# A change to a kernel

A Trainium2 kernel in Tile. Each change is traced through the code before it is run; then its result is given, and at the end why.

## The reference

~~~python
import numpy as np
import jax
import jax.numpy as jnp
def _softmax(x, axis=-1):
    return jax.nn.softmax(x, axis=axis)
def _gelu(x):
    return jax.nn.gelu(x, approximate=True)
def _silu(x):
    return jax.nn.silu(x)
def _sigmoid(x):
    return jax.nn.sigmoid(x)
def _layernorm(x, axis=-1, eps=1e-05):
    m = jnp.mean(x, axis=axis, keepdims=True)
    v = jnp.var(x, axis=axis, keepdims=True)
    return (x - m) / jnp.sqrt(v + eps)
def _scatter_add(tgt, idx, src, axis=0):
    return tgt.at[idx].add(src)
def _segment_sum(src, seg, n):
    return jax.ops.segment_sum(src, seg, n)
kernel_name = 'mk_xattn_seq_d1_seqx_r4_bc1146'
def setup_inputs(seed: int=0):
    np.random.seed(seed)
    _w = jnp.asarray
    def _rec_inputs():
        import jax
        import jax.numpy as jnp
        _rk = jax.random.key(seed)
        x = -0.0003929 + 0.9999 * jax.random.normal(jax.random.fold_in(_rk, 1), (32, 112, 512), jnp.float32)
        _lenS = 112 - jax.random.randint(jax.random.fold_in(_rk, 7), (32,), 0, max(1, 112 // 4) + 1, jnp.int32)
        _lenS2 = 375 - jax.random.randint(jax.random.fold_in(_rk, 8), (32,), 0, max(1, 375 // 4) + 1, jnp.int32)
        _ctx_2048P = jax.random.normal(jax.random.fold_in(_rk, 11), (32, 16, 512), jnp.float32)
        _ctx_2048c = jax.random.dirichlet(jax.random.fold_in(_rk, 511), 0.3 * jnp.ones((16,), jnp.float32), (32, 375))
        _ctx_2048t = jnp.einsum('bsk,bkd->bsd', _ctx_2048c, _ctx_2048P)
        _ctx_2048t = _ctx_2048t * jax.lax.rsqrt(jnp.mean(jnp.square(_ctx_2048t)) + 1e-12) * 0.953939
        ctx_2048 = -8.57375e-05 + 0.999917 * (_ctx_2048t + 0.3 * jax.random.normal(jax.random.fold_in(_rk, 611), (32, 375, 512), jnp.float32))
        _validS = jnp.arange(112)[None, :] < _lenS[:, None]
        _validS2 = jnp.arange(375)[None, :] < _lenS2[:, None]
        _causal = jnp.tril(jnp.ones((112, 112), dtype=bool))
        mask_BxS2_bf1 = jnp.ones((32, 375), dtype=bool)
        return (x, ctx_2048, mask_BxS2_bf1)
    x, ctx_2048, mask_BxS2_bf1 = _rec_inputs()
    def _L0_xattn_setup():
        import jax, jax.numpy as jnp
        import numpy as np
        HIDDEN = 512
        HEADS = 16
        HEAD_DIM = HIDDEN // HEADS
        LN_EPS = 1e-05
        GATE_INIT = 0.5
        def _layer_norm(x, gamma, beta):
            mu = jnp.mean(x, axis=-1, keepdims=True)
            var = jnp.mean(jnp.square(x - mu), axis=-1, keepdims=True)
            return (x - mu) * jax.lax.rsqrt(var + LN_EPS) * gamma + beta
        key = jax.random.key(seed)
        ks = jax.random.split(key, 8)
        B, T_TEXT, T_AUDIO = (4, 512, 375)
        s = 0.02
        return {'hidden_states': jax.random.normal(ks[0], (B, T_TEXT, HIDDEN), jnp.float32), 'audio_kv': jax.random.normal(ks[1], (B, T_AUDIO, HIDDEN), jnp.float32), 'audio_attention_mask': jnp.ones((B, T_AUDIO), dtype=bool), 'Wq': jax.random.normal(ks[2], (HIDDEN, HIDDEN), jnp.float32) * s, 'Wk': jax.random.normal(ks[3], (HIDDEN, HIDDEN), jnp.float32) * s, 'Wv': jax.random.normal(ks[4], (HIDDEN, HIDDEN), jnp.float32) * s, 'Wo': jax.random.normal(ks[5], (HIDDEN, HIDDEN), jnp.float32) * s, 'ln_gamma': jnp.ones((HIDDEN,), jnp.float32), 'ln_beta': jnp.zeros((HIDDEN,), jnp.float32), 'gate': jnp.array([GATE_INIT], jnp.float32)}
    _L0_xattn_all = _L0_xattn_setup()
    _L0_xattn_in = {k: v for k, v in _L0_xattn_all.items() if k in ('Wq', 'Wk', 'Wv', 'Wo', 'ln_gamma', 'ln_beta', 'gate')}
    del _L0_xattn_all
    return {'x': x, 'ctx_2048': ctx_2048, 'mask_BxS2_bf1': mask_BxS2_bf1, 'L0_xattn_Wq': _L0_xattn_in['Wq'], 'L0_xattn_Wk': _L0_xattn_in['Wk'], 'L0_xattn_Wv': _L0_xattn_in['Wv'], 'L0_xattn_Wo': _L0_xattn_in['Wo'], 'L0_xattn_ln_gamma': _L0_xattn_in['ln_gamma'], 'L0_xattn_ln_beta': _L0_xattn_in['ln_beta'], 'L0_xattn_gate': _L0_xattn_in['gate']}
def reference(x, ctx_2048, mask_BxS2_bf1, L0_xattn_Wq, L0_xattn_Wk, L0_xattn_Wv, L0_xattn_Wo, L0_xattn_ln_gamma, L0_xattn_ln_beta, L0_xattn_gate):
    import jax
    import jax.numpy as jnp
    def _L0_xattn_ref(hidden_states, audio_kv, audio_attention_mask, Wq, Wk, Wv, Wo, ln_gamma, ln_beta, gate):
        import jax, jax.numpy as jnp
        import numpy as np
        HIDDEN = 512
        HEADS = 16
        HEAD_DIM = HIDDEN // HEADS
        LN_EPS = 1e-05
        GATE_INIT = 0.5
        def _layer_norm(x, gamma, beta):
            mu = jnp.mean(x, axis=-1, keepdims=True)
            var = jnp.mean(jnp.square(x - mu), axis=-1, keepdims=True)
            return (x - mu) * jax.lax.rsqrt(var + LN_EPS) * gamma + beta
        B, Tt, D = hidden_states.shape
        Ta = audio_kv.shape[1]
        scale = HEAD_DIM ** (-0.5)
        a = _layer_norm(audio_kv, ln_gamma, ln_beta)
        Q = (hidden_states @ Wq.T).reshape(B, Tt, HEADS, HEAD_DIM).transpose(0, 2, 1, 3)
        K = (a @ Wk.T).reshape(B, Ta, HEADS, HEAD_DIM).transpose(0, 2, 1, 3)
        V = (a @ Wv.T).reshape(B, Ta, HEADS, HEAD_DIM).transpose(0, 2, 1, 3)
        scores = jnp.einsum('bhtd,bhsd->bhts', Q, K) * scale
        mask = audio_attention_mask[:, None, None, :]
        scores = jnp.where(mask, scores, jnp.float32(-jnp.inf))
        attn = jax.nn.softmax(scores, axis=-1)
        out = jnp.einsum('bhts,bhsd->bhtd', attn, V)
        out = out.transpose(0, 2, 1, 3).reshape(B, Tt, D)
        out = out @ Wo.T
        return hidden_states + jnp.tanh(gate) * out
    x = _L0_xattn_ref(x, ctx_2048, mask_BxS2_bf1, L0_xattn_Wq, L0_xattn_Wk, L0_xattn_Wv, L0_xattn_Wo, L0_xattn_ln_gamma, L0_xattn_ln_beta, L0_xattn_gate)
    return x
_drawn_inputs = setup_inputs
def setup_inputs(seed=0):
    import zlib
    import numpy as np
    out = dict(_drawn_inputs(seed))
    spreads = {'L0_xattn_ln_gamma': (1.0, 0.6), 'L0_xattn_ln_beta': (0.0, 0.8)}
    factors = {'L0_xattn_Wq': 8.0, 'L0_xattn_Wk': 8.0}
    for name, (base, spread) in spreads.items():
        noise = np.random.default_rng([zlib.crc32(name.encode()), seed]).standard_normal(out[name].shape)
        drawn = base * np.exp(spread * noise) if base else spread * noise
        out[name] = jnp.asarray(drawn.astype(out[name].dtype))
    for name, factor in factors.items():
        out[name] = (out[name] * factor).astype(out[name].dtype)
    return out
~~~

## The kernel

This version passes the check below.

~~~python
import heapq
import math
from contextlib import ExitStack
import concourse.bass as bass
import concourse.tile as tile
from concourse import mybir
from concourse.masks import make_identity
from concourse._compat import with_exitstack
F32 = mybir.dt.float32
F32R = mybir.dt.float32r
F16 = mybir.dt.float16
U32 = mybir.dt.uint32
AF = mybir.ActivationFunctionType
ALU = mybir.AluOpType
AX = mybir.AxisListType
PSUM = bass.MemoryType.PSUM
G = 4
H = 16
HD = 32
KT = 4
NC3 = 3
CP = 125
NAT = 9
CW = CP
NS = NC3 * CW
KP = NS + 3
VP = 2 * HD + 2
BIG = 32768.0
EXP_MASK = 0x7F800000
LOG_TOP = 12.0 * math.log(2.0)
EPS = 1e-5
SQRT_D = math.sqrt(512.0)
X_TOP = 4096.0
WQ_TOP = 32.0
WO_TOP = 4096.0
Q_DOWN = 1.0 / 8192.0
@with_exitstack
def xattn_kernel(
    ctx: ExitStack,
    tc: tile.TileContext,
    x: bass.AP,
    cx: bass.AP,
    mask: bass.AP,
    wq: bass.AP,
    wk: bass.AP,
    wv: bass.AP,
    wo: bass.AP,
    gamma: bass.AP,
    beta: bass.AP,
    gate: bass.AP,
    out: bass.AP,
):
    nc = tc.nc
    B, NQ, D = x.shape
    NG = B // G
    GQ = G * NQ
    AW = GQ + 16
    keep = ctx.enter_context(tc.tile_pool(name="keep", bufs=1))
    ps_pj = ctx.enter_context(tc.tile_pool(name="ps_pj", bufs=3, space=PSUM))
    ps_qk = ctx.enter_context(tc.tile_pool(name="ps_qk", bufs=2, space=PSUM))
    ps_mx = ctx.enter_context(tc.tile_pool(name="ps_mx", bufs=2, space=PSUM))
    ps_av = ctx.enter_context(tc.tile_pool(name="ps_av", bufs=1, space=PSUM))
    def kt(shape, dt, name):
        return keep.tile(shape, dt, name=name, tag=name)
    seq = [0]
    queue = []
    clock = [0.0]
    def put(pos, fn, *a):
        seq[0] += 1
        heapq.heappush(queue, (pos, seq[0], fn, a))
    def later(delay, fn, *a):
        put(clock[0] + delay, fn, *a)
    def drain():
        while queue:
            pos, _, fn, a = heapq.heappop(queue)
            clock[0] = pos
            fn(*a)
    def nm(s):
        seq[0] += 1
        return f"{s}_{seq[0]}"
    def bank():
        return ps_pj.tile([128, 512], F32, name=nm("pj"), tag="pj")
    ident = kt([128, 128], F32, "ident")
    wT = {}
    for w in "kvqo":
        wT[w] = (kt([128, KT, D], F16, f"w{w}h"), kt([128, KT, D], F16, f"w{w}l"))
    bk = kt([128, KT], F32, "bk")
    bv = kt([128, KT], F32, "bv")
    bvr = kt([128, D], F32, "bvr")
    qc = kt([128, 1], F32, "qc")
    x16 = tuple(kt([128, G * D], F16, f"x16{i}") for i in range(2))
    o16 = tuple(kt([128, D], F16, f"o16{i}") for i in range(2))
    tg = kt([128, 1], F32, "tg")
    mbias = kt([128, NC3, B], F32, "mbias")
    mrow = kt([B, KP], F16, "mrow")
    kst_all = kt([128, 2, H, KP], F16, "kst")
    qst_all = kt([128, 2, G, H, NQ], F16, "qst")
    vct_all = kt([128, 2, NC3, H, VP], F16, "vct")
    at_all = kt([128, 2, NAT, AW], F16, "at")
    kst = [kst_all[:, i] for i in range(2)]
    qst = [qst_all[:, i // G, i % G] for i in range(2 * G)]
    vct = [vct_all[:, i] for i in range(2)]
    ath = [at_all[:, 0, i] for i in range(NAT)]
    atl = [at_all[:, 1, i] for i in range(NAT)]
    xh = tuple(kt([128, NC3 * D], F16, f"xh{i}") for i in range(2))
    aT_all = kt([128, 2, 2, NC3, KT, 128], F16, "aT")
    aT = [[aT_all[:, b, i] for i in range(2)] for b in range(2)]
    khi = kt([128, KT, KP], F16, "khi")
    klo = kt([128, KT, KP], F16, "klo")
    x_pool = ctx.enter_context(tc.tile_pool(name="x_pool", bufs=1))
    cx_pool = ctx.enter_context(tc.tile_pool(name="cx_pool", bufs=2))
    def load_ctx(b):
        t = cx_pool.tile([128, NC3, D], F32, name=nm("cx"), tag="cx")
        src = cx[b].rearrange("(p c) f -> p c f", c=NC3)
        nc.sync.dma_start(out=t[0:112], in_=src[0:112])
        nc.sync.dma_start(out=t[112:CP], in_=src[112:CP])
        return t
    st = {}
    def load_next(b):
        st["cx", b] = load_ctx(b)
    w_pool = ctx.enter_context(tc.tile_pool(name="w_pool", bufs=2))
    xt_pool = ctx.enter_context(tc.tile_pool(name="xt_pool", bufs=1))
    q_pool = ctx.enter_context(tc.tile_pool(name="q_pool", bufs=2))
    mhalf = kt([128, NC3], F32, "mhalf")
    half = kt([128, KT], F32, "half")
    def ln(b, gap=1.2, lag=2.0, lo_eng=None, turn_at=16.8):
        lo_eng = lo_eng or nc.gpsimd
        t = st["cx", b]
        s6 = w_pool.tile([128, NC3, 6], F32, name=nm("s6"), tag="s6")
        mv = w_pool.tile([128, NC3, 2], F32, name=nm("mv"), tag="mv")
        rs = w_pool.tile([128, NC3], F32, name=nm("rs"), tag="rs")
        ve = w_pool.tile([128, NC3], F32, name=nm("ve"), tag="ve")
        def stats(c):
            ins = nc.vector.bn_stats(out=s6[:CP, c], in_=t[:CP, c])
            if b in (1, 2):
                tc.keep_in_program_order(ins)
            nc.vector.bn_aggr(out=mv[:CP, c], in_=s6[:CP, c])
        def rstd():
            nc.gpsimd.tensor_scalar(out=ve[:CP], in0=mv[:CP, :, 1], scalar1=EPS, scalar2=None, op0=ALU.add)
            nc.gpsimd.tensor_tensor(rs[:CP], ve[:CP], mhalf[:CP], op=ALU.pow)
        def norm(c):
            nc.vector.tensor_scalar(
                out=t[:CP, c],
                in0=t[:CP, c],
                scalar1=mv[:CP, c, 0:1],
                scalar2=rs[:CP, c : c + 1],
                op0=ALU.subtract,
                op1=ALU.mult,
            )
        def hi(c):
            nc.vector.tensor_copy(xh[0][:CP, D * c : D * c + D], t[:CP, c])
        def lo(c):
            lo_eng.tensor_tensor(
                xh[1][:CP, D * c : D * c + D], t[:CP, c], xh[0][:CP, D * c : D * c + D], op=ALU.subtract
            )
        def turn_over(i):
            nc.sync.dma_start(
                out=aT[b % 2][i].rearrange("p c k s -> p (c k) s"), in_=xh[i], transpose=True
            )
        for c in range(NC3):
            later(gap * c, stats, c)
            later(gap * (c + 3) + lag, norm, c)
            later(gap * (c + 3) + lag + 0.1, hi, c)
            later(gap * (c + 3) + lag + 0.2, lo, c)
        later(gap * 2 + 0.1, rstd)
        later(turn_at, turn_over, 0)
        later(turn_at + 1.6, turn_over, 1)
    def split3(p, lhs, rhs, data_left=True):
        pairs = ((0, 0), (0, 1), (1, 0)) if data_left else ((0, 0), (1, 0), (0, 1))
        fns = []
        for i, (a, b) in enumerate(pairs):
            for k in range(KT):
                first, last = i == 0 and k == 0, i == 2 and k == KT - 1
                fns.append((lhs(a, k), rhs(b, k), first, last))
        for l, r, f, s in fns:
            nc.tensor.matmul(p, l, r, start=f, stop=s)
    def k_proj(b, m):
        p = bank()
        a = aT[b % 2]
        split3(
            p[:, :NS].rearrange("p (c s) -> p c s", c=NC3),
            lambda i, k: wT["k"][i][:, k, 128 * m : 128 * m + 128],
            lambda i, k: a[i][:, :, k, 0:CP],
            data_left=False,
        )
        pv, hi, lo, bi = p[:, :NS], khi[:, m, 0:NS], klo[:, m, 0:NS], bk[:, m : m + 1]
        later(2.0, lambda: nc.scalar.activation(hi, pv, AF.Identity, bias=bi))
        later(
            2.8,
            lambda: nc.vector.scalar_tensor_tensor(
                out=lo, in0=pv, scalar=bi, in1=hi, op0=ALU.add, op1=ALU.subtract
            ),
        )
    def q_load(g):
        t = x_pool.tile([128, G, D], F32, name=nm("x"), tag="x")
        nc.sync.dma_start(out=t[:NQ], in_=x[G * g : G * g + G].rearrange("b q f -> q b f"))
        st["x", g] = t
    def over(t, off, n=KT):
        d = "a b c d e"[: 2 * len(t.shape) - 3]
        f = t.rearrange(f"p {d} -> p ({d})")
        return f[:, off : off + 2 * n * D].bitcast(F32).rearrange("p (m i) -> p m i", m=n)
    nat = {
        "k": over(qst_all, 0),
        "q": over(kst_all, H * KP),
        "v": over(vct_all, 2 * NC3 * H * VP - 2 * KT * D),
        "o": over(at_all, 0),
    }
    def load_perm(t, w):
        for j in range(4):
            nc.sync.dma_start(
                out=t[32 * j : 32 * j + 32],
                in_=w[128 * j : 128 * j + 128].rearrange("(m d) i -> d m i", d=HD),
            )
    def load_nat(t, w):
        nc.sync.dma_start(out=t, in_=w.rearrange("(m p) i -> p m i", p=128))
    def spread_max(dst, col):
        p = ps_av.tile([128, 512], F32, name=nm("sp"), tag="av")
        n = col.shape[0]
        nc.tensor.matmul(p[:, :n], col.broadcast_to([n, 128]), ident[:n, :n], start=True, stop=True)
        later(0.5, lambda: nc.vector.tensor_reduce(out=dst, in_=p[:, :n], axis=AX.X, op=ALU.max))
    def pow2(dst, src):
        nc.vector.tensor_scalar(
            out=dst.bitcast(U32), in0=src.bitcast(U32), scalar1=EXP_MASK, scalar2=None, op0=ALU.bitwise_and
        )
    def k_stack(b, j):
        t = kst[b % 2]
        if j == 0:
            nc.sync.dma_start(out=t[96:97], in_=mrow[b : b + 1].unsqueeze(1).broadcast_to([1, H, KP]))
        for r, s in ((0, khi), (64, khi), (32, klo)):
            nc.sync.dma_start(out=t[r : r + 32, 4 * j : 4 * j + 4], in_=s[32 * j : 32 * j + 32])
    def v_proj(b, c):
        p = bank()
        a = aT[b % 2]
        split3(
            p,
            lambda i, k: a[i][:, c, k],
            lambda i, k: wT["v"][i][:, k],
        )
        v = vct[b % 2]
        pv = p[:CP].rearrange("p (h d) -> p h d", h=H)
        hi, lo = v[:CP, c, :, 0:HD], v[:CP, c, :, HD + 1 : VP - 1]
        later(2.7, lambda: nc.scalar.copy(hi, pv))
        later(3.5, lambda: nc.vector.tensor_tensor(lo, pv, hi, op=ALU.subtract))
    def q_scale(g, lag=2.5, gap=0.9):
        t = st["x", g]
        ax = w_pool.tile([128, G + 1], F32, name=nm("ax"), tag="ax")
        d = w_pool.tile([128, 1], F32, name=nm("d"), tag="d")
        p2 = w_pool.tile([128, 1], F32, name=nm("p2"), tag="p2")
        sc = q_pool.tile([128, 1], F32, name=nm("sc"), tag="sc", bufs=3)
        st["sc", g] = sc
        xT = tuple(xt_pool.tile([128, G, KT, NQ], F16, name=nm("xT"), tag=f"xT{i}") for i in range(2))
        st["xT", g] = xT
        st["q", g] = tuple(q_pool.tile([128, G, KT, NQ], F16, name=nm("q"), tag=f"q{i}", bufs=1) for i in range(2))
        def top(i):
            nc.vector.tensor_reduce(
                out=ax[:NQ, i : i + 1], in_=t[:NQ, i], axis=AX.X, op=ALU.max, apply_absolute_value=True
            )
        def tops():
            nc.vector.tensor_reduce(out=ax[:NQ, G : G + 1], in_=ax[:NQ, 0:G], axis=AX.X, op=ALU.max)
            spread_max(d, ax[:NQ, G : G + 1])
        def fin():
            nc.vector.tensor_scalar(out=d, in0=d, scalar1=1e-30, scalar2=None, op0=ALU.max)
            pow2(p2, d)
            nc.vector.tensor_scalar(out=d, in0=p2, scalar1=1.0 / X_TOP, scalar2=None, op0=ALU.mult)
            nc.vector.reciprocal(d, d)
            nc.vector.tensor_scalar(out=sc, in0=p2, scalar1=qc, scalar2=None, op0=ALU.mult)
        def hi(i):
            nc.scalar.activation(x16[0][:NQ, D * i : D * i + D], t[:NQ, i], AF.Copy, scale=d[:NQ])
        def lo(i):
            nc.vector.scalar_tensor_tensor(
                out=x16[1][:NQ, D * i : D * i + D],
                in0=t[:NQ, i],
                scalar=d[:NQ],
                in1=x16[0][:NQ, D * i : D * i + D],
                op0=ALU.mult,
                op1=ALU.subtract,
            )
        def turn_over(i):
            nc.sync.dma_start(
                out=xT[i].rearrange("p b k q -> p (b k) q"), in_=x16[i][:NQ], transpose=True
            )
        for i in range(G):
            later(0.6 * i, top, i)
            later(lag + 1.6 + gap * i, hi, i)
            later(lag + 1.6 + gap * (i + 1), lo, i)
        later(lag, tops)
        later(lag + 0.9, fin)
        later(lag + 1.7 + 4 * gap, turn_over, 0)
        later(lag + 1.7 + 5 * gap, turn_over, 1)
    def q_proj(g, m):
        p = bank()
        xT = st["xT", g]
        pv = p[:, :GQ].rearrange("p (b q) -> p b q", b=G)
        split3(
            pv,
            lambda i, k: wT["q"][i][:, k, 128 * m : 128 * m + 128],
            lambda i, k: xT[i][:, :, k],
            data_left=False,
        )
        hi, lo = st["q", g]
        later(2.4, lambda: nc.scalar.activation(hi[:, :, m], pv, AF.Copy, scale=Q_DOWN))
        later(
            3.2,
            lambda: nc.vector.scalar_tensor_tensor(
                out=lo[:, :, m], in0=pv, scalar=Q_DOWN, in1=hi[:, :, m], op0=ALU.mult, op1=ALU.subtract
            ),
        )
    def q_stack(g, j, r):
        src = st["q", g][r == 64]
        t = qst_all[r : r + 32, g % 2, :, 4 * j : 4 * j + 4]
        nc.sync.dma_start(out=t, in_=src[32 * j : 32 * j + 32])
    def max_head(b, h):
        if h == 0:
            st["M", b] = w_pool.tile([128, H], F32, name=nm("M"), tag="M")
        p = ps_mx.tile([128, 512], F32, name=nm("mx"), tag="mx")
        nc.tensor.matmul(p[:NQ, :NS], qst[b % (2 * G)][:97, h], kst[b % 2][:97, h, 0:NS], start=True, stop=True)
        m = st["M", b][:NQ, h : h + 1]
        later(0.3, lambda: nc.vector.tensor_reduce(out=m, in_=p[:NQ, :NS], axis=AX.X, op=ALU.max))
    def max_rows(b):
        p = bank()
        nc.tensor.transpose(p[:H, :NQ], st["M", b][:NQ], ident[:NQ, :NQ])
        mm = w_pool.tile([H, 2, NQ], F16, name=nm("mm"), tag="mm")
        t = qst[b % (2 * G)]
        def rows():
            nc.vector.tensor_scalar(out=mm[:, 0], in0=p[:H, :NQ], scalar1=-1.0 / BIG, scalar2=None, op0=ALU.mult)
            nc.vector.scalar_tensor_tensor(
                out=mm[:, 1], in0=mm[:, 0], scalar=-BIG, in1=p[:H, :NQ], op0=ALU.mult, op1=ALU.subtract
            )
            for r in range(2):
                nc.sync.dma_start(out=t[97 + r : 98 + r], in_=mm[:, r])
        later(0.3, rows)
    def at_slot(b, g, c):
        return (3 * (4 * b + g) + c) % NAT
    def qk(b, g, c):
        p = ps_qk.tile([128, 512], F32, name=nm("qk"), tag="qk")
        k, q = kst[b % 2], qst[b % (2 * G)]
        for i in range(4):
            h = 4 * g + i
            nc.tensor.matmul(
                p[:, NQ * i : NQ * i + NQ], k[:99, h, CW * c : CW * c + 128], q[:99, h], start=True, stop=True
            )
        s = at_slot(b, g, c)
        e = e_pool.tile([128, D], F32, name=nm("e"), tag="e")
        sc = st["sc", b // G][:CP]
        bi = mbias[:CP, c, b : b + 1]
        hi, lo = ath[s][:CP, :GQ], atl[s][:CP, :GQ]
        later(0.3, lambda: nc.scalar.activation(e[:CP, :GQ], p[:CP, :GQ], AF.Exp, bias=bi, scale=sc))
        later(0.9, lambda: nc.scalar.copy(hi, e[:CP, :GQ]))
        later(1.7, lambda: nc.gpsimd.tensor_tensor(lo, e[:CP, :GQ], hi, op=ALU.subtract))
    def av(b, g):
        if g == 0:
            st["o", b] = o_pool.tile([128, H, HD], F32, name=nm("o"), tag="o")
        p = ps_av.tile([128, 512], F32, name=nm("av"), tag="av")
        p = p[:, : 4 * VP].rearrange("p (i v) -> p i v", i=4)
        v = vct[b % 2]
        for i in range(4):
            h = 4 * g + i
            for c in range(NC3):
                s = at_slot(b, g, c)
                nc.tensor.matmul(
                    p[:, i, 0 : VP - 1], ath[s][:CP, NQ * i : NQ * i + 128], v[:CP, c, h, 0 : VP - 1],
                    start=c == 0, stop=False, skip_group_check=True,
                )
            for c in range(NC3):
                s = at_slot(b, g, c)
                nc.tensor.matmul(
                    p[:, i, 0 : HD + 1], atl[s][:CP, NQ * i : NQ * i + 128], v[:CP, c, h, 0 : HD + 1],
                    start=False, stop=c == 2, skip_group_check=True,
                )
        t = w_pool.tile([128, 4, HD], F32, name=nm("t"), tag="t")
        u = w_pool.tile([128, 4, HD], F32, name=nm("u"), tag="u", bufs=1)
        r = w_pool.tile([128, 4, 1], F32, name=nm("r"), tag="r")
        o = st["o", b][:NQ, 4 * g : 4 * g + 4]
        def evac():
            nc.vector.reciprocal(r[:NQ], p[:NQ, :, HD : HD + 1])
            nc.vector.tensor_tensor(u[:NQ], p[:NQ, :, 0:HD], t[:NQ], op=ALU.add)
            nc.vector.tensor_tensor(o, u[:NQ], r[:NQ].broadcast_to([NQ, 4, HD]), op=ALU.mult)
        later(0.8, lambda: nc.scalar.copy(t[:NQ], p[:NQ, :, HD + 1 : VP - 1]))
        later(1.3, evac)
    def o_trans(b):
        xf = w_pool.tile([128, D], F32, name=nm("xf"), tag="xf")
        nc.sync.dma_start(out=xf[:NQ], in_=x[b])
        st["xf", b] = xf
        o = st["o", b].rearrange("p h d -> p (h d)")[:NQ]
        hi, lo = o16[0][:NQ], o16[1][:NQ]
        oT = tuple(o_pool.tile([128, KT, NQ], F16, name=nm("oT"), tag=f"oT{i}", bufs=2) for i in range(2))
        st["oT", b] = oT
        def turn_over(i):
            nc.sync.dma_start(out=oT[i], in_=(hi, lo)[i], transpose=True)
        nc.gpsimd.tensor_tensor(o, o, bvr[:NQ], op=ALU.add)
        later(0.6, lambda: nc.scalar.copy(hi, o))
        later(1.2, lambda: nc.vector.tensor_tensor(lo, o, hi, op=ALU.subtract))
        later(1.3, turn_over, 0)
        later(1.9, turn_over, 1)
    def o_proj(b):
        p = bank()
        oT = st["oT", b]
        split3(p[:NQ], lambda i, k: oT[i][:, k], lambda i, k: wT["o"][i][:, k])
        xf = st["xf", b]
        def fin():
            nc.vector.scalar_tensor_tensor(
                out=xf[:NQ], in0=p[:NQ], scalar=tg[:NQ], in1=xf[:NQ], op0=ALU.mult, op1=ALU.add
            )
            nc.sync.dma_start(out=out[b], in_=xf[:NQ])
        later(2.8, fin)
    e_pool = ctx.enter_context(tc.tile_pool(name="e_pool", bufs=3))
    with tc.tile_pool(name="prep", bufs=1) as prep:
        bb = over(at_all, 2 * KT * D, 1)[:, 0]
        g4 = prep.tile([2 * KT, 128], F32, name="g4")
        gT = prep.tile([128, 2 * KT], F32, name="gT")
        gmx = prep.tile([128, 1], F32, name="gmx")
        mk = prep.tile([B, CP * NC3], mybir.dt.uint8, name="mk")
        mf = prep.tile([B, NC3, CW], F32, name="mf")
        gt = prep.tile([128, 1], F32, name="gt")
        rbig = prep.tile([1, KP], F16, name="rbig")
        rone = prep.tile([1, KP], F16, name="rone")
        def small(name, n=KT):
            return prep.tile([128, n], F32, name=name)
        ss = {w: small(f"ss_{w}") for w in "kqv"}
        rn = {w: small(f"rn_{w}") for w in "kqv"}
        up = {w: small(f"up_{w}") for w in "kv"}
        dn = {w: small(f"dn_{w}") for w in "kv"}
        gm = small("gm", 1)
        bm = small("bm", 1)
        ones = small("ones", 1)
        sb = small("sb")
        dno = small("dno")
        dnq = small("dnq")
        rq = small("rq", 1)
        om = small("om", 2)
        bias = {"k": bk, "v": bv}
        def norm_a(w, m, sq):
            nc.scalar.activation(sq, nat[w][:, m], AF.Square, accum_out=ss[w][:, m : m + 1])
        def norm_v(w, m, sq):
            nc.vector.scalar_tensor_tensor(
                out=sq, in0=nat[w][:, m], scalar=1.0, in1=nat[w][:, m], op0=ALU.mult, op1=ALU.mult,
                accum_out=ss[w][:, m : m + 1],
            )
        def norms(w):
            nc.gpsimd.tensor_scalar(out=ss[w], in0=ss[w], scalar1=1e-30, scalar2=None, op0=ALU.max)
            nc.gpsimd.tensor_tensor(rn[w], ss[w], half, op=ALU.pow)
        def dot(w, m):
            t = e_pool.tile([128, D], F32, name=nm("dot"), tag="e")
            nc.gpsimd.tensor_tensor(t, nat[w][:, m], bb, op=ALU.mult)
            later(4.0, lambda: nc.scalar.activation(t, t, AF.Copy, accum_out=bias[w][:, m : m + 1]))
        def dot_v(w, m):
            nc.vector.scalar_tensor_tensor(
                out=sq[1], in0=nat[w][:, m], scalar=1.0, in1=bb, op0=ALU.mult, op1=ALU.mult,
                accum_out=bias[w][:, m : m + 1],
            )
        def factors(w):
            nc.vector.tensor_scalar(out=rn[w], in0=rn[w], scalar1=gmx, scalar2=1e-30, op0=ALU.mult, op1=ALU.max)
            pow2(dn[w], rn[w])
            nc.vector.tensor_scalar(out=dn[w], in0=dn[w], scalar1=1.0 / 1024.0, scalar2=None, op0=ALU.mult)
            nc.vector.reciprocal(up[w], dn[w])
        def scale_v(w, m, by):
            nc.vector.tensor_scalar(
                out=nat[w][:, m], in0=nat[w][:, m], scalar1=by[:, m : m + 1], scalar2=None, op0=ALU.mult
            )
        def scale_a(w, m, by):
            nc.scalar.activation(nat[w][:, m], nat[w][:, m], AF.Copy, scale=by[:, m : m + 1])
        def turn_raw(w, k, rows):
            hi, lo = wT[w][0][:, k], wT[w][1][:, k]
            p = bank()
            for m in range(KT):
                nc.tensor.transpose(p[:, 128 * m : 128 * m + 128], nat[w][:, m, 128 * k : 128 * k + 128], ident)
            s = rows[:, k : k + 1]
            t = e_pool.tile([128, D], F32, name=nm("raw"), tag="e")
            later(0.5, lambda: nc.scalar.activation(t, p, AF.Copy, scale=s))
            later(1.0, lambda: nc.scalar.activation(hi, p, AF.Copy, scale=s))
            later(1.6, lambda: nc.gpsimd.tensor_tensor(lo, t, hi, op=ALU.subtract))
        def turn(w, k, rows=None):
            hi, lo = wT[w][0][:, k], wT[w][1][:, k]
            p = bank()
            for m in range(KT):
                nc.tensor.transpose(p[:, 128 * m : 128 * m + 128], nat[w][:, m, 128 * k : 128 * k + 128], ident)
            if rows is None:
                later(0.5, lambda: nc.scalar.copy(hi, p))
                later(1.1, lambda: nc.vector.tensor_tensor(lo, p, hi, op=ALU.subtract))
            else:
                s = rows[:, k : k + 1]
                later(0.5, lambda: nc.scalar.activation(hi, p, AF.Copy, scale=s))
                later(
                    1.1,
                    lambda: nc.vector.scalar_tensor_tensor(
                        out=lo, in0=p, scalar=s, in1=hi, op0=ALU.mult, op1=ALU.subtract
                    ),
                )
        def gamma_cols():
            p = bank()
            nc.tensor.transpose(p[:, : 2 * KT], g4, ident[: 2 * KT, : 2 * KT])
            nc.vector.tensor_copy(gT, p[:, : 2 * KT])
            nc.vector.tensor_reduce(out=gm, in_=gT[:, :KT], axis=AX.X, op=ALU.max, apply_absolute_value=True)
            nc.vector.scalar_tensor_tensor(
                out=sb, in0=gT[:, KT:], scalar=1.0, in1=gT[:, KT:], op0=ALU.mult, op1=ALU.mult, accum_out=bm
            )
            q = bank()
            nc.tensor.matmul(q[:, :128], gm.broadcast_to([128, 128]), ident, start=True, stop=True)
            nc.tensor.matmul(q[:, 128:129], bm.broadcast_to([128, 128]), ones, start=True, stop=True)
            def total():
                nc.vector.tensor_reduce(out=gmx, in_=q[:, :128], axis=AX.X, op=ALU.max)
                nc.vector.tensor_scalar(out=bm, in0=q[:, 128:129], scalar1=1e-30, scalar2=None, op0=ALU.max)
                nc.gpsimd.tensor_tensor(bm, bm, half[:, 0:1], op=ALU.pow)
                nc.vector.scalar_tensor_tensor(
                    out=gmx, in0=gmx, scalar=SQRT_D, in1=bm, op0=ALU.mult, op1=ALU.add
                )
            later(0.5, total)
        def q_bound():
            nc.vector.tensor_tensor(rn["q"], rn["q"], dn["k"], op=ALU.mult)
            nc.vector.tensor_reduce(out=rq, in_=rn["q"], axis=AX.X, op=ALU.max)
            spread_max(rq, rq)
            def fin():
                pow2(rq, rq)
                nc.vector.tensor_scalar(
                    out=qc, in0=rq, scalar1=1.0 / (WQ_TOP * X_TOP * Q_DOWN * math.sqrt(HD)), scalar2=None, op0=ALU.mult
                )
                nc.vector.tensor_scalar(out=rq, in0=rq, scalar1=1.0 / WQ_TOP, scalar2=None, op0=ALU.mult)
                nc.vector.reciprocal(rq, rq)
                nc.vector.tensor_scalar(out=dnq, in0=dn["k"], scalar1=rq, scalar2=None, op0=ALU.mult)
            later(0.6, fin)
        def o_bound():
            nc.vector.tensor_reduce(
                out=om[:, 0:1], in_=nat["o"].rearrange("p m i -> p (m i)"), axis=AX.X, op=ALU.max,
                apply_absolute_value=True,
            )
            nc.vector.tensor_reduce(out=om[:, 1:2], in_=dn["v"], axis=AX.X, op=ALU.max)
            spread_max(om[:, 0:1], om[:, 0:1])
            def second():
                spread_max(om[:, 1:2], om[:, 1:2])
            def fin():
                nc.vector.tensor_scalar(
                    out=om[:, 0:1], in0=om[:, 0:1], scalar1=1e-30, scalar2=om[:, 1:2], op0=ALU.max, op1=ALU.mult
                )
                pow2(om[:, 1:2], om[:, 0:1])
                nc.vector.tensor_scalar(out=om[:, 0:1], in0=om[:, 1:2], scalar1=1.0 / WO_TOP, scalar2=None, op0=ALU.mult)
                nc.vector.tensor_tensor(tg, tg, om[:, 0:1], op=ALU.mult)
                nc.vector.reciprocal(om[:, 0:1], om[:, 0:1])
                nc.vector.tensor_scalar(out=dno, in0=dn["v"], scalar1=om[:, 0:1], scalar2=None, op0=ALU.mult)
            later(0.7, second)
            later(1.4, fin)
        def bias_rows():
            p = bank()
            for k in range(KT):
                nc.tensor.matmul(
                    p[:, 128 * k : 128 * k + 128], bv[:, k : k + 1].broadcast_to([128, 128]), ident, start=True, stop=True
                )
            nc.vector.tensor_copy(bvr, p)
        def masks():
            nc.vector.tensor_copy(mf, mk.rearrange("b (p c) -> b c p", c=NC3))
            nc.vector.memset(mrow, 0.0)
            nc.vector.tensor_scalar(
                out=mrow[:, 0:NS].rearrange("b (c p) -> b c p", c=NC3),
                in0=mf,
                scalar1=BIG,
                scalar2=-BIG,
                op0=ALU.mult,
                op1=ALU.add,
            )
            p = bank()
            for c in range(NC3):
                nc.tensor.transpose(p[:CW, c * B : c * B + B], mf[:, c], ident[:B, :B])
            nc.vector.tensor_scalar(
                out=mbias[:CW],
                in0=p[:CW, : NC3 * B].rearrange("p (c b) -> p c b", c=NC3),
                scalar1=1e30,
                scalar2=-1e30,
                op0=ALU.mult,
                op1=ALU.add,
            )
            nc.vector.tensor_scalar(out=mbias[:CW], in0=mbias[:CW], scalar1=LOG_TOP, scalar2=None, op0=ALU.add)
        def const_rows():
            for i in range(2):
                t = qst_all[96:97, i].rearrange("p b h q -> p (b h) q")
                nc.sync.dma_start(out=t, in_=rbig[:, 0:NQ].unsqueeze(1).broadcast_to([1, G * H, NQ]))
            for t in kst:
                nc.sync.dma_start(out=t[97:98], in_=rbig.unsqueeze(1).broadcast_to([1, H, KP]))
                nc.sync.dma_start(out=t[98:99], in_=rone.unsqueeze(1).broadcast_to([1, H, KP]))
        def pads():
            nc.gpsimd.memset(khi[:, :, NS:KP], 0.0)
            nc.gpsimd.memset(klo[:, :, NS:KP], 0.0)
            nc.gpsimd.memset(vct_all[:, :, :, :, HD : HD + 1], 1.0)
        with tc.manual_schedule():
            make_identity(nc, ident)
            nc.gpsimd.memset(half, 0.5)
            nc.gpsimd.memset(ones, 1.0)
            nc.gpsimd.memset(mhalf, -0.5)
            for i in range(2):
                nc.gpsimd.memset(xh[i][96:128], 0.0)
            nc.gpsimd.memset(rbig, BIG)
            nc.gpsimd.memset(rone, 1.0)
            nc.scalar.activation(tg, half[:, 0:1], AF.Exp)
            nc.sync.dma_start(out=g4[:KT], in_=gamma.rearrange("(k p) -> k p", p=128))
            nc.sync.dma_start(out=g4[KT:], in_=beta.rearrange("(k p) -> k p", p=128))
            load_next(0)
            load_perm(nat["k"], wk)
            nc.sync.dma_start(out=bb, in_=beta.partition_broadcast(128))
            load_perm(nat["q"], wq)
            q_load(0)
            nc.sync.dma_start(out=mk, in_=mask)
            nc.sync.dma_start(out=gt, in_=gate.partition_broadcast(128))
            load_nat(nat["v"], wv)
            if B > 1:
                load_next(1)
            load_nat(nat["o"], wo)
            sq = [ps_qk.tile([128, D], F32, name=nm("sq"), tag="qk") for _ in range(2)]
            def warm(n):
                p = ps_mx.tile([128, 512], F32, name=nm("warm"), tag="mx")
                for _ in range(n):
                    nc.tensor.matmul(p[:, :128], ident, ident, start=True, stop=True)
            put(3.5, gamma_cols)
            put(5.0, ln, 0, 0.7, 1.2, nc.vector, 5.4)
            put(5.1, warm, 12)
            for m in range(3):
                put(8.7 + 0.65 * m, norm_a, "k", m, sq[0])
            put(9.7, norm_v, "k", 3, sq[1])
            put(10.8, norms, "k")
            for m in range(3):
                put(10.3 + 0.6 * m, dot_v, "k", m)
            put(12.1, factors, "k")
            put(12.7, scale_v, "k", 0, up["k"])
            put(12.7, scale_a, "k", 1, up["k"])
            put(13.1, scale_v, "k", 2, up["k"])
            put(13.3, scale_a, "k", 3, up["k"])
            put(12.4, warm, 6)
            for k in range(KT):
                put(13.9 + 0.5 * k, turn, "k", k, gT)
            put(17.9, dot_v, "k", 3)
            put(18.5, lambda: nc.vector.tensor_tensor(bk, bk, up["k"], op=ALU.mult))
            for m in range(KT):
                put(16.9 + 1.95 * m, k_proj, 0, m)
                put(20.2 + 0.4 * m, scale_v, "q", m, dnq)
                put(15.0 + 0.65 * m, norm_a, "q", m, sq[0])
                put(17.5 + 1.2 * m, dot, "v", m)
            put(20.3, q_scale, 0, 3.0)
            put(18.0, norms, "q")
            put(19.0, q_bound)
            put(21.6, turn, "q", 0)
            put(22.65, turn, "q", 1)
            put(23.1, turn, "q", 2)
            put(24.65, turn, "q", 3)
            put(26.0, const_rows)
            for m in range(KT):
                put(30.5 + 2.3 * m, q_proj, 0, m)
                put(25.6 + 0.65 * m, norm_a, "v", m, sq[1])
                put(29.7 + 0.4 * m, scale_v, "v", m, up["v"])
            put(28.0, norms, "v")
            put(29.0, factors, "v")
            put(31.3, lambda: nc.vector.tensor_tensor(bv, bv, up["v"], op=ALU.mult))
            for k in range(KT):
                put((31.15, 31.2, 33.45, 33.5)[k], turn, "v", k, gT)
            put(34.0, pads)
            drain()
        masks()
        nc.scalar.activation(tg, gt, AF.Tanh)
        o_bound()
        drain()
        for k in range(KT):
            turn_raw("o", k, dno)
            drain()
        bias_rows()
        drain()
        nc.gpsimd.memset(at_all[:, :, :, GQ:AW], 0.0)
        drain()
    o_pool = ctx.enter_context(tc.tile_pool(name="o_pool", bufs=1))
    if NG > 1:
        q_load(1)
    if B > 2:
        load_next(2)
    ctx.enter_context(tc.manual_schedule(engines={mybir.EngineType.SP}))
    L = 30.4
    LN_AT, LOAD_AT, OT_AT, OP_AT = 17.0, 5.2, 22.0, 29.5
    for t in range(B):
        z = t * L
        if t:
            for m in range(KT):
                put(z + 2.57 * m, k_proj, t, m)
        f = z if t else -10.0
        for j in range(4):
            put(f + 12.0 + 2.0 * j, k_stack, t, j)
        if t % G == 0:
            for j in range(4):
                for i in range(3):
                    put(f + 1.0 + 0.5 * (3 * j + i), q_stack, t // G, j, 32 * i)
        for c in range(NC3):
            put(f + 10.3 + 4.1 * c, v_proj, t, c)
        for h in range(H):
            put(z + 17.0 + 1.55 * h, max_head, t, h)
        put(z + 42.2, max_rows, t)
        if t == 0 and B > 1:
            put(-9.0, ln, 1)
        if t + 2 < B:
            put(z + LN_AT, ln, t + 2)
        if t + 3 < B:
            put(z + LOAD_AT, load_next, t + 3)
        g, r = divmod(t, G)
        g += 1
        if g < NG:
            if r == 0:
                put(z + 0.3, q_scale, g)
            if r == 1 and g + 1 < NG:
                put(z + 23.1, q_load, g + 1)
            put(z + 26.3, q_proj, g, r)
        for hg in range(4):
            for c in range(NC3):
                put(z + 46.0 + 2.0 * (3 * hg + c), qk, t, hg, c)
            put(z + 46.0 + 6.0 * hg + 7.6, av, t, hg)
        put(z + 2 * L + OT_AT, o_trans, t)
        put(z + 2 * L + OP_AT, o_proj, t)
    drain()
_INS = (
    "x",
    "ctx_2048",
    "mask_BxS2_bf1",
    "L0_xattn_Wq",
    "L0_xattn_Wk",
    "L0_xattn_Wv",
    "L0_xattn_Wo",
    "L0_xattn_ln_gamma",
    "L0_xattn_ln_beta",
    "L0_xattn_gate",
)
def kernel(**inputs):
    import numpy as _np
    import concourse.bacc as _bacc
    from concourse.bass_utils import run_bass_kernel_spmd as _run
    nc = _bacc.Bacc("TRN2", target_bir_lowering=False, num_devices=1)
    arrays, args = {}, []
    for name in _INS:
        a = _np.ascontiguousarray(inputs[name])
        if a.dtype == _np.bool_:
            a = a.view(_np.uint8)
        arrays[f"in_{name}_dram"] = a
        args.append(nc.dram_tensor(f"in_{name}_dram", a.shape, mybir.dt.from_np(a.dtype), kind="ExternalInput").ap())
    shape = tuple(inputs["x"].shape)
    args.append(nc.dram_tensor("out_0_dram", shape, F32, kind="ExternalOutput").ap())
    with tile.TileContext(nc, schedule_with_timeline_sim=True) as tc:
        xattn_kernel(tc, *args)
    r = _run(nc, [arrays], core_ids=[0])
    return r.results[0]["out_0_dram"]
~~~

## The check

Each version is built for the chip and then run in the instruction-level simulator with its race detector on. The run must end, and the outputs must be finite and agree with the reference within bounds. A version can fail by a data race, a semaphore race, a deadlock, NaN or inf, wrong values, a read of memory that it has not written, or a refusal by the build. The simulator fills memory that was never written with NaN and refuses most reads of bytes that still belong to an earlier tile. Tile gives a tile its slot at its first write; tiles of one tag take their slots in the order in which the code first writes them, while other ready work may be reordered; a deadlock over slots is found when the kernel is built.

## Change 1, to the kernel above

~~~diff
--- before.py
+++ after.py
@@ -20,7 +20,7 @@
 KT = 4
 NC3 = 3
 CP = 125
-NAT = 9
+NAT = 6
 CW = CP
 NS = NC3 * CW
 KP = NS + 3
@@ -93,11 +93,11 @@
     tg = kt([128, 1], F32, "tg")
     mbias = kt([128, NC3, B], F32, "mbias")
     mrow = kt([B, KP], F16, "mrow")
-    kst_all = kt([128, 2, H, KP], F16, "kst")
+    kst_all = kt([128, 3, H, KP], F16, "kst")
     qst_all = kt([128, 2, G, H, NQ], F16, "qst")
     vct_all = kt([128, 2, NC3, H, VP], F16, "vct")
     at_all = kt([128, 2, NAT, AW], F16, "at")
-    kst = [kst_all[:, i] for i in range(2)]
+    kst = [kst_all[:, i] for i in range(3)]
     qst = [qst_all[:, i // G, i % G] for i in range(2 * G)]
     vct = [vct_all[:, i] for i in range(2)]
     ath = [at_all[:, 0, i] for i in range(NAT)]
@@ -105,8 +105,7 @@
     xh = tuple(kt([128, NC3 * D], F16, f"xh{i}") for i in range(2))
     aT_all = kt([128, 2, 2, NC3, KT, 128], F16, "aT")
     aT = [[aT_all[:, b, i] for i in range(2)] for b in range(2)]
-    khi = kt([128, KT, KP], F16, "khi")
-    klo = kt([128, KT, KP], F16, "klo")
+    khl = kt([128, 2, KT, KP], F16, "khl")
     x_pool = ctx.enter_context(tc.tile_pool(name="x_pool", bufs=1))
     cx_pool = ctx.enter_context(tc.tile_pool(name="cx_pool", bufs=2))
     def load_ctx(b):
@@ -123,8 +122,11 @@
     q_pool = ctx.enter_context(tc.tile_pool(name="q_pool", bufs=2))
     mhalf = kt([128, NC3], F32, "mhalf")
     half = kt([128, KT], F32, "half")
-    def ln(b, gap=1.2, lag=2.0, lo_eng=None, turn_at=16.8):
+    LN_FAST = (0.7, 3.3, 3.3, 3.4, 0.7, 5.4, 7.0)
+    LN_SLOW = (3.0, 11.0, 11.7, 12.4, 4.0, 26.0, 27.7)
+    def ln(b, at=LN_SLOW, lo_eng=None):
         lo_eng = lo_eng or nc.gpsimd
+        gap, norm_at, hi_at, lo_at, step, t0_at, t1_at = at
         t = st["cx", b]
         s6 = w_pool.tile([128, NC3, 6], F32, name=nm("s6"), tag="s6")
         mv = w_pool.tile([128, NC3, 2], F32, name=nm("mv"), tag="mv")
@@ -159,12 +161,12 @@
             )
         for c in range(NC3):
             later(gap * c, stats, c)
-            later(gap * (c + 3) + lag, norm, c)
-            later(gap * (c + 3) + lag + 0.1, hi, c)
-            later(gap * (c + 3) + lag + 0.2, lo, c)
+            later(norm_at + step * c, norm, c)
+            later(hi_at + step * c, hi, c)
+            later(lo_at + step * c, lo, c)
         later(gap * 2 + 0.1, rstd)
-        later(turn_at, turn_over, 0)
-        later(turn_at + 1.6, turn_over, 1)
+        later(t0_at, turn_over, 0)
+        later(t1_at, turn_over, 1)
     def split3(p, lhs, rhs, data_left=True):
         pairs = ((0, 0), (0, 1), (1, 0)) if data_left else ((0, 0), (1, 0), (0, 1))
         fns = []
@@ -183,7 +185,7 @@
             lambda i, k: a[i][:, :, k, 0:CP],
             data_left=False,
         )
-        pv, hi, lo, bi = p[:, :NS], khi[:, m, 0:NS], klo[:, m, 0:NS], bk[:, m : m + 1]
+        pv, hi, lo, bi = p[:, :NS], khl[:, 0, m, 0:NS], khl[:, 1, m, 0:NS], bk[:, m : m + 1]
         later(2.0, lambda: nc.scalar.activation(hi, pv, AF.Identity, bias=bi))
         later(
             2.8,
@@ -223,11 +225,11 @@
             out=dst.bitcast(U32), in0=src.bitcast(U32), scalar1=EXP_MASK, scalar2=None, op0=ALU.bitwise_and
         )
     def k_stack(b, j):
-        t = kst[b % 2]
+        t = kst[b % 3]
         if j == 0:
             nc.sync.dma_start(out=t[96:97], in_=mrow[b : b + 1].unsqueeze(1).broadcast_to([1, H, KP]))
-        for r, s in ((0, khi), (64, khi), (32, klo)):
-            nc.sync.dma_start(out=t[r : r + 32, 4 * j : 4 * j + 4], in_=s[32 * j : 32 * j + 32])
+        for r, i in ((0, 0), (64, 0), (32, 1)):
+            nc.sync.dma_start(out=t[r : r + 32, 4 * j : 4 * j + 4], in_=khl[32 * j : 32 * j + 32, i])
     def v_proj(b, c):
         p = bank()
         a = aT[b % 2]
@@ -241,16 +243,20 @@
         hi, lo = v[:CP, c, :, 0:HD], v[:CP, c, :, HD + 1 : VP - 1]
         later(2.7, lambda: nc.scalar.copy(hi, pv))
         later(3.5, lambda: nc.vector.tensor_tensor(lo, pv, hi, op=ALU.subtract))
-    def q_scale(g, lag=2.5, gap=0.9):
+    Q_FAST = ((0.0, 0.6, 1.2, 1.8), 3.0, 3.9, (4.6, 5.5, 6.4, 7.3), 0.9, 8.3, 9.2)
+    Q_SECOND = ((0.0, 1.0, 2.0, 3.0), 5.0, 6.0, (8.0, 10.0, 12.0, 14.0), 1.5, 17.0, 18.7)
+    def q_slow(L):
+        return (
+            (0.0, 6.0, 12.0, 18.0), 22.0, 23.0, (L, L + 12.0, 2 * L, 2 * L + 12.0), 3.0, 3 * L + 1.0, 3 * L + 2.7
+        )
+    def q_scale(g, at):
+        top_at, tops_at, fin_at, hi_at, lo_lag, t0_at, t1_at = at
         t = st["x", g]
         ax = w_pool.tile([128, G + 1], F32, name=nm("ax"), tag="ax")
         d = w_pool.tile([128, 1], F32, name=nm("d"), tag="d")
         p2 = w_pool.tile([128, 1], F32, name=nm("p2"), tag="p2")
-        sc = q_pool.tile([128, 1], F32, name=nm("sc"), tag="sc", bufs=3)
+        sc = q_pool.tile([128, 1], F32, name=nm("sc"), tag="sc", bufs=4)
         st["sc", g] = sc
-        xT = tuple(xt_pool.tile([128, G, KT, NQ], F16, name=nm("xT"), tag=f"xT{i}") for i in range(2))
-        st["xT", g] = xT
-        st["q", g] = tuple(q_pool.tile([128, G, KT, NQ], F16, name=nm("q"), tag=f"q{i}", bufs=1) for i in range(2))
         def top(i):
             nc.vector.tensor_reduce(
                 out=ax[:NQ, i : i + 1], in_=t[:NQ, i], axis=AX.X, op=ALU.max, apply_absolute_value=True
@@ -276,18 +282,27 @@
                 op1=ALU.subtract,
             )
         def turn_over(i):
+            if i == 0:
+                st["xT", g] = tuple(
+                    xt_pool.tile([128, G, KT, NQ], F16, name=nm("xT"), tag=f"xT{i}") for i in range(2)
+                )
+            xT = st["xT", g]
             nc.sync.dma_start(
                 out=xT[i].rearrange("p b k q -> p (b k) q"), in_=x16[i][:NQ], transpose=True
             )
         for i in range(G):
-            later(0.6 * i, top, i)
-            later(lag + 1.6 + gap * i, hi, i)
-            later(lag + 1.6 + gap * (i + 1), lo, i)
-        later(lag, tops)
-        later(lag + 0.9, fin)
-        later(lag + 1.7 + 4 * gap, turn_over, 0)
-        later(lag + 1.7 + 5 * gap, turn_over, 1)
+            later(top_at[i], top, i)
+            later(hi_at[i], hi, i)
+            later(hi_at[i] + lo_lag, lo, i)
+        later(tops_at, tops)
+        later(fin_at, fin)
+        later(t0_at, turn_over, 0)
+        later(t1_at, turn_over, 1)
     def q_proj(g, m):
+        if m == 0:
+            st["q", g] = tuple(
+                q_pool.tile([128, G, KT, NQ], F16, name=nm("q"), tag=f"q{i}", bufs=1) for i in range(2)
+            )
         p = bank()
         xT = st["xT", g]
         pv = p[:, :GQ].rearrange("p (b q) -> p b q", b=G)
@@ -313,11 +328,11 @@
         if h == 0:
             st["M", b] = w_pool.tile([128, H], F32, name=nm("M"), tag="M")
         p = ps_mx.tile([128, 512], F32, name=nm("mx"), tag="mx")
-        nc.tensor.matmul(p[:NQ, :NS], qst[b % (2 * G)][:97, h], kst[b % 2][:97, h, 0:NS], start=True, stop=True)
+        nc.tensor.matmul(p[:NQ, :NS], qst[b % (2 * G)][:97, h], kst[b % 3][:97, h, 0:NS], start=True, stop=True)
         m = st["M", b][:NQ, h : h + 1]
         later(0.3, lambda: nc.vector.tensor_reduce(out=m, in_=p[:NQ, :NS], axis=AX.X, op=ALU.max))
     def max_rows(b):
-        p = bank()
+        p = ps_mx.tile([128, 512], F32, name=nm("mx"), tag="mx")
         nc.tensor.transpose(p[:H, :NQ], st["M", b][:NQ], ident[:NQ, :NQ])
         mm = w_pool.tile([H, 2, NQ], F16, name=nm("mm"), tag="mm")
         t = qst[b % (2 * G)]
@@ -333,7 +348,7 @@
         return (3 * (4 * b + g) + c) % NAT
     def qk(b, g, c):
         p = ps_qk.tile([128, 512], F32, name=nm("qk"), tag="qk")
-        k, q = kst[b % 2], qst[b % (2 * G)]
+        k, q = kst[b % 3], qst[b % (2 * G)]
         for i in range(4):
             h = 4 * g + i
             nc.tensor.matmul(
@@ -383,7 +398,7 @@
         st["xf", b] = xf
         o = st["o", b].rearrange("p h d -> p (h d)")[:NQ]
         hi, lo = o16[0][:NQ], o16[1][:NQ]
-        oT = tuple(o_pool.tile([128, KT, NQ], F16, name=nm("oT"), tag=f"oT{i}", bufs=2) for i in range(2))
+        oT = tuple(o_pool.tile([128, KT, NQ], F16, name=nm("oT"), tag=f"oT{i}", bufs=1) for i in range(2))
         st["oT", b] = oT
         def turn_over(i):
             nc.sync.dma_start(out=oT[i], in_=(hi, lo)[i], transpose=True)
@@ -410,7 +425,6 @@
         gT = prep.tile([128, 2 * KT], F32, name="gT")
         gmx = prep.tile([128, 1], F32, name="gmx")
         mk = prep.tile([B, CP * NC3], mybir.dt.uint8, name="mk")
-        mf = prep.tile([B, NC3, CW], F32, name="mf")
         gt = prep.tile([128, 1], F32, name="gt")
         rbig = prep.tile([1, KP], F16, name="rbig")
         rone = prep.tile([1, KP], F16, name="rone")
@@ -546,6 +560,7 @@
                 )
             nc.vector.tensor_copy(bvr, p)
         def masks():
+            mf = e_pool.tile([128, D], F32, name="mf", tag="e")[:B, :NS].rearrange("b (c p) -> b c p", c=NC3)
             nc.vector.tensor_copy(mf, mk.rearrange("b (p c) -> b c p", c=NC3))
             nc.vector.memset(mrow, 0.0)
             nc.vector.tensor_scalar(
@@ -576,8 +591,7 @@
                 nc.sync.dma_start(out=t[97:98], in_=rbig.unsqueeze(1).broadcast_to([1, H, KP]))
                 nc.sync.dma_start(out=t[98:99], in_=rone.unsqueeze(1).broadcast_to([1, H, KP]))
         def pads():
-            nc.gpsimd.memset(khi[:, :, NS:KP], 0.0)
-            nc.gpsimd.memset(klo[:, :, NS:KP], 0.0)
+            nc.gpsimd.memset(khl[:, :, :, NS:KP], 0.0)
             nc.gpsimd.memset(vct_all[:, :, :, :, HD : HD + 1], 1.0)
         with tc.manual_schedule():
             make_identity(nc, ident)
@@ -608,7 +622,7 @@
                 for _ in range(n):
                     nc.tensor.matmul(p[:, :128], ident, ident, start=True, stop=True)
             put(3.5, gamma_cols)
-            put(5.0, ln, 0, 0.7, 1.2, nc.vector, 5.4)
+            put(5.0, ln, 0, LN_FAST, nc.vector)
             put(5.1, warm, 12)
             for m in range(3):
                 put(8.7 + 0.65 * m, norm_a, "k", m, sq[0])
@@ -631,7 +645,7 @@
                 put(20.2 + 0.4 * m, scale_v, "q", m, dnq)
                 put(15.0 + 0.65 * m, norm_a, "q", m, sq[0])
                 put(17.5 + 1.2 * m, dot, "v", m)
-            put(20.3, q_scale, 0, 3.0)
+            put(20.3, q_scale, 0, Q_FAST)
             put(18.0, norms, "q")
             put(19.0, q_bound)
             put(21.6, turn, "q", 0)
@@ -668,44 +682,47 @@
         load_next(2)
     ctx.enter_context(tc.manual_schedule(engines={mybir.EngineType.SP}))
     L = 30.4
-    LN_AT, LOAD_AT, OT_AT, OP_AT = 17.0, 5.2, 22.0, 29.5
+    KS_GAP, MX_AT, MX_GAP, MR_LAG, QK_LAG, QK_GAP = 2.0, 15.0, 1.8, 1.0, 4.0, 2.4
+    AV_LAG, OT_LAG, OP_LAG, LN_AT, LOAD_AT = 9.5, 2.0, 12.0, -5.5, 21.0
     for t in range(B):
         z = t * L
+        f = z if t else -10.0
+        g, r = divmod(t, G)
         if t:
             for m in range(KT):
                 put(z + 2.57 * m, k_proj, t, m)
-        f = z if t else -10.0
         for j in range(4):
-            put(f + 12.0 + 2.0 * j, k_stack, t, j)
-        if t % G == 0:
+            put(f + 12.0 + KS_GAP * j, k_stack, t, j)
+        if r == 0:
             for j in range(4):
                 for i in range(3):
-                    put(f + 1.0 + 0.5 * (3 * j + i), q_stack, t // G, j, 32 * i)
+                    put(f + 4.0 + 0.6 * (3 * j + i), q_stack, g, j, 32 * i)
         for c in range(NC3):
-            put(f + 10.3 + 4.1 * c, v_proj, t, c)
+            put((z + L if t else -10.0) + 10.3 + 4.1 * c, v_proj, t, c)
         for h in range(H):
-            put(z + 17.0 + 1.55 * h, max_head, t, h)
-        put(z + 42.2, max_rows, t)
-        if t == 0 and B > 1:
-            put(-9.0, ln, 1)
-        if t + 2 < B:
-            put(z + LN_AT, ln, t + 2)
+            put(z + MX_AT + MX_GAP * h, max_head, t, h)
+        put(z + MX_AT + 16 * MX_GAP + MR_LAG, max_rows, t)
+        if t + 1 < B:
+            put(z + LN_AT, ln, t + 1)
         if t + 3 < B:
             put(z + LOAD_AT, load_next, t + 3)
-        g, r = divmod(t, G)
-        g += 1
-        if g < NG:
-            if r == 0:
-                put(z + 0.3, q_scale, g)
-            if r == 1 and g + 1 < NG:
-                put(z + 23.1, q_load, g + 1)
-            put(z + 26.3, q_proj, g, r)
+        if t == 0 and NG > 1:
+            put(0.3, q_scale, 1, Q_SECOND)
+        if r == 0 and t and g + 2 < NG:
+            put(z + 2.0, q_load, g + 2)
+        if t == 0 and NG > 2:
+            put(20.0, q_load, 2)
+        if r == 1 and g + 2 < NG:
+            put(z + 3.0, q_scale, g + 2, q_slow(L))
+        if g + 1 < NG:
+            put(z + 26.3, q_proj, g + 1, r)
+        q0 = z + MX_AT + 16 * MX_GAP + QK_LAG
         for hg in range(4):
             for c in range(NC3):
-                put(z + 46.0 + 2.0 * (3 * hg + c), qk, t, hg, c)
-            put(z + 46.0 + 6.0 * hg + 7.6, av, t, hg)
-        put(z + 2 * L + OT_AT, o_trans, t)
-        put(z + 2 * L + OP_AT, o_proj, t)
+                put(q0 + QK_GAP * (3 * hg + c), qk, t, hg, c)
+            put(q0 + 3 * QK_GAP * hg + AV_LAG, av, t, hg)
+        put(q0 + 9 * QK_GAP + AV_LAG + OT_LAG, o_trans, t)
+        put(q0 + 9 * QK_GAP + AV_LAG + OP_LAG, o_proj, t)
     drain()
 _INS = (
     "x",
~~~

### Trace

**Step 1. The diff, hunk by hunk.**
- `NAT` 9 to 6: the `at_all` ring, `at_slot`, and the overlays `nat["o"]` and `bb`.
- `kst_all` gets three slots, indexed `b % 3`.
- `khi`/`klo` become `khl[:, 0]`/`khl[:, 1]`.
- `ln` takes a table of times.
- `k_proj` and `k_stack` address `khl`.
- `q_scale` takes a table. `sc` has 4 bufs. xT is made in `turn_over(0)` and the q tiles in `q_proj` m=0.
- `max_rows` moves from tag pj to tag mx.
- oT goes to 1 buf.
- `mf` becomes a tile of tag e.
- `pads` does one memset of `khl` in place of two.
- The main timetable is rewritten. `v_proj` runs one period later, and `ln(t+1)` replaces `ln(t+2)`.

**Step 2. Overlays on the smaller ring.** Does `bb` still fit? `at_all` has 2·6·464 = 5568 halves per partition. `nat["o"]` covers 0..4096. `bb = over(at_all, 2 * KT * D, 1)` covers 4096..5120. Both fit and do not overlap. The pad memset of `at_all[:, :, :, GQ:AW]` comes after the last `turn_raw`. `nat["q"]` covers 6048..10144 of `kst_all`, inside slot 1. `turn` of q ends at 24.65, and `const_rows` at 26.0 writes afterwards.

**Step 3. Space.** The keep pool: ident 512, weights 32768, bk/bv/qc/tg 40, bvr 2048, x16 8192, o16 2048, mbias 384, mrow 756, kst 36288, qst 28672, vct 12672, at 11136, xh 6144, aT 12288, khl 6048, mhalf/half 28. That is 160024 bytes. x is 8192, cx 12288, w_pool 6984, xT 7168, q with sc 7184, e 6144, and o_pool 2048 + 1792 = 3840. The total is 211824. Rounding each tile to 32 bytes adds about 560, giving 212384. The Trainium skill's SBUF page gives 224 − 16, about 208 KiB. A few hundred bytes are left. The prep phase stands at about 211.6 thousand without `mf`, so it fits too. The margin is narrow but positive.

**Step 4. The attention ring.** q0 = z+15+28.8+4 = z+47.8. `qk` number n runs at q0+2.4n and writes hi at +0.9 and lo at +1.7. `av` hg runs at q0+7.2hg+9.5.
- hg=0 reads slots 0..2. The last lo is at q0+6.5, and the read is at q0+9.5. n=6 overwrites slot 0 at q0+15.3.
- hg=3 (z+78.9) reads slots 3..5. The next batch writes slot 0 at z+79.1, which hg=2 read at z+71.7, and slot 3 at about z+86.3.

Emission order therefore keeps every value. The read `NQ*i : NQ*i+128` ends at 464 = AW, and the pads are zeroed.

**Step 5. kst, three slots.** `k_proj(t)` ends its lo at z+7.71+2.8 = z+10.5. `k_stack` copies at z+12..18, and the next `k_proj` writes khl at z+32.4. `max_head` h runs at z+15+1.8h, so heads 4j come at 15+7.2j, after 12+2j. The last `qk` is at z+74.2, and the same slot is rewritten at z+103.2. For t=0, `k_stack` runs at 2..8. Who writes slot 2, rows 96..98? `for t in kst` writes 97 and 98 for all three slots, and `k_stack` j=0 writes 96. Columns NS:KP come from the khl memset. `CW*2+128` = 378 = KP. No byte is unwritten.

**Step 6. Late `v_proj` against aT.** `v_proj(t,2)` is at z+L+18.5. `ln(t+2)` starts at z+L−5.5 and turns at z+L+20.5, writing the same aT half. The read is emitted 2.0 earlier. At the start, v(1,2) is at 79.3 and the turn of ln(3) at 81.3. `k_proj(t+1)` follows its turns (z+20.5, 22.2) at z+30.4. The vct writes of t fall at z+43.4..52.4, before av at z+57.3. Those of t+2 begin at z+104.2, after z+78.9.

**Step 7. `ln` and cx.** Slow: stats 0,3,6; rstd 6.1; norm 11; hi 11.7; lo 12.4; step 4; so the last lo is at 20.4, before the turn at 26. Fast puts norm and hi both at 3.3. The heap breaks the tie by `seq`, and norm is pushed first. `load_next(t+3)` at z+21.0 takes the slot of cx(t+1), whose last reader is at z+14.9. `keep_in_program_order` is not shown, but the stats it covers depend only on earlier lines.

**Step 8. The query chain.**
- `Q_FAST` reproduces the old positions.
- `q_scale(1)` at 0.3 has its last lo at 15.8 and turns at 17.3 and 19.0. `q_load(2)` comes at 20.0 and `q_proj(1,0)` at 26.3.
- For a middle group, `q_scale(g+2)` starts at z(4g)+33.4 and its last lo is at +109.2. It turns at +125.6 and +127.3. `q_proj(g+1,3)` reads the old xT at +117.5, before that. `q_proj(g+2,0)` reads the new one at +147.9.
- The next `q_load(g+3)` is at z(4g+4)+2 = +123.6, after x was read.
- The q tiles' new write at z(4g)+28.7 follows `q_stack` ending at +10.6.
- `q_scale` reaches group 7, and loads cover 3..7 after the special loads.
- Four sc slots outlive their `qk` readers.

The generator's inner `i` does not change the parameter `i` of `turn_over`.

**Step 9. Slots and a possible deadlock, SP being in order.** Could a tile be awaited whose reader stands later in the code?
- pj per period: o_proj −0.3..2.5, k 0..10.5, v 10.3..22.0, q 26.3..29.5, at most two or three live.
- mx: `max_rows` 44.8..45.1, next head at 45.4.
- av bank: evac ends at 5.0, 12.2, 19.4 or 28.2 modulo L, and `spread_max` holds it 25.0..25.5 (for g=1 at 5.3..5.8, before any av).
- o: last read z+82.1, next write z+89.0.
- oT: read by `o_proj` at z+90.9, next turn z+112.6.
- e: gap 2.4, life 1.4.

Nothing waits on a later line.

**Step 10. `mf` and legality.** The `[:B, :NS]` view of a [128,512] fp32 tile is written in full by `tensor_copy` before the mask arithmetic and the transposes. It is SBUF and fp32 as before. `max_rows` transposes into a single bank, and VectorE reads it. All transposing DMAs stay on SP, so the two-stream corruption that the DMA page warns of does not arise. `rows` writes qst 97..98 at z+45.1, before `qk` at z+47.8.

**Step 11. Weighing.** No ordering fault was found. The riskiest access is the rewrite of aT only 2.0 after the delayed `v_proj`. It is closed by `put((z + L if t else -10.0) + 10.3 + 4.1 * c, v_proj, t, c)` against `LN_AT` = −5.5 plus 26.0, with Tile tracking the reuse. What remains is the thin SBUF margin of a few hundred bytes. The forecast is a pass.

Verdict before the run: it passes the check (chance of passing: 88 in 100).

### Result

The version passed the check.

## Why change 1 passed

A near version gave wrong values:

~~~text
output 0 (32, 112, 512): relative error 6.799e-02 (under 2e-2 is asked for); farthest at (1, 30, 304): 1.1282318830490112 for 1.7855980396270752
~~~

From that version to this one (the hunks that bear on the fault; 11 others are left out):

~~~diff
--- before.py
+++ after.py
@@ -684,6 +683,6 @@
     ctx.enter_context(tc.manual_schedule(engines={mybir.EngineType.SP}))
     L = 30.4
-    KS_GAP, MX_AT, MX_GAP, MR_LAG, QK_LAG, QK_GAP = 5.5, 15.0, 1.8, 1.0, 4.0, 2.4
-    AV_LAG, OT_LAG, OP_LAG, LN_AT, LOAD_AT = 9.5, 2.0, 12.0, 4.0, 2.0
+    KS_GAP, MX_AT, MX_GAP, MR_LAG, QK_LAG, QK_GAP = 2.0, 15.0, 1.8, 1.0, 4.0, 2.4
+    AV_LAG, OT_LAG, OP_LAG, LN_AT, LOAD_AT = 9.5, 2.0, 12.0, -5.5, 21.0
     for t in range(B):
         z = t * L
@@ -700,12 +699,10 @@
                     put(f + 4.0 + 0.6 * (3 * j + i), q_stack, g, j, 32 * i)
         for c in range(NC3):
-            put(f + 10.3 + 4.1 * c, v_proj, t, c)
+            put((z + L if t else -10.0) + 10.3 + 4.1 * c, v_proj, t, c)
         for h in range(H):
             put(z + MX_AT + MX_GAP * h, max_head, t, h)
         put(z + MX_AT + 16 * MX_GAP + MR_LAG, max_rows, t)
-        if t == 0 and B > 1:
-            put(-9.0, ln, 1)
-        if t + 2 < B:
-            put(z + LN_AT, ln, t + 2)
+        if t + 1 < B:
+            put(z + LN_AT, ln, t + 1)
         if t + 3 < B:
             put(z + LOAD_AT, load_next, t + 3)
~~~

Tile orders conflicting accesses in program order. A rewrite emitted before an older read therefore gives wrong values, not a race; this rule comes from the code and the run.

The places that decide between the two versions are the shared `xh` and `vct`. Here `put(z + LN_AT, ln, t + 1)` spaces every slow `ln` by 30.4. `ln(1)` turns `xh` at 20.5 and 22.2, and `ln(2)` first writes it at 36.6. `put((z + L if t else -10.0) + 10.3 + 4.1 * c, v_proj, t, c)` puts batch t+2's first `vct` write at z+104.2, after the last `av` at z+78.9.

The near version breaks both:
- `put(-9.0, ln, 1)` turns at 17.0 and 18.7, but `ln(2)` at 4.0 writes `xh` chunk 0 at 15.7 (hi) and 16.4 (lo). Batch 1 gets batch 2's chunk 0.
- Undelayed `v_proj` of t+2 writes `vct` chunks 0 and 1 from z+73.8 and z+77.9, before `av` hg=3 at z+78.9. Heads 12 to 15 of batches 0 to 29 are wrong.

The message's farthest element, in batch 1, fits both; the likely larger part there is `xh`. Neither was run alone.

The first kernel was protected by earlier times: `ln(1)` turned by 9.4 against a write at 22.7, and the last `av` was at z+71.6.

On a chip. No chip run of this version is shown, and a pass in the simulator leaves that open.

The trace in hindsight. The forecast was right. Step 6 decided half of it: `vct` writes of t+2 at z+104.2 against `av` at z+78.9, which recounts correctly. Step 7 compared the last lo with the turn inside one `ln` only. It never compared the turns with the next `ln`'s writes to `xh`, which is 22.2 against 36.6 and holds. The trace named the `aT` rewrite as riskiest. That 2.0 distance is real, but the near run broke elsewhere. The pass settles the space doubt of step 3, and step 7's unshown `keep_in_program_order` did no harm in the run.

To carry over. When a software timetable is shifted over single or double buffers, compare for each buffer the last read of one batch with the first write of the next user, and do the irregular first batch separately from the steady period.
